# Attention PSUM banks re-divided (three score banks, one shared bank for maxima, denominators and output projection), projection issued in halves, and earlier starts for the expert phase

A Trainium2 kernel in raw Bass, reviewed for correctness before it was run.

## The reference

~~~python
import numpy as np
import jax
import jax.numpy as jnp
def _softmax(x, axis=-1):
    return jax.nn.softmax(x, axis=axis)
def _gelu(x):
    return jax.nn.gelu(x, approximate=True)
def _silu(x):
    return jax.nn.silu(x)
def _sigmoid(x):
    return jax.nn.sigmoid(x)
def _layernorm(x, axis=-1, eps=1e-05):
    m = jnp.mean(x, axis=axis, keepdims=True)
    v = jnp.var(x, axis=axis, keepdims=True)
    return (x - m) / jnp.sqrt(v + eps)
def _scatter_add(tgt, idx, src, axis=0):
    return tgt.at[idx].add(src)
def _segment_sum(src, seg, n):
    return jax.ops.segment_sum(src, seg, n)
kernel_name = 'mk_flamingo_gated_d2_seqx_r4_cd4c29'
def setup_inputs(seed: int=0):
    np.random.seed(seed)
    _w = jnp.asarray
    def _rec_inputs():
        import jax
        import jax.numpy as jnp
        _rk = jax.random.key(seed)
        x = -0.0002928 + 1 * jax.random.normal(jax.random.fold_in(_rk, 1), (1, 2048, 256), jnp.float32)
        _lenS = 2048 - jax.random.randint(jax.random.fold_in(_rk, 7), (1,), 0, max(1, 2048 // 4) + 1, jnp.int32)
        _lenS2 = 1601 - jax.random.randint(jax.random.fold_in(_rk, 8), (1,), 0, max(1, 1601 // 4) + 1, jnp.int32)
        _ctx_1024P = jax.random.normal(jax.random.fold_in(_rk, 11), (1, 16, 256), jnp.float32)
        _ctx_1024c = jax.random.dirichlet(jax.random.fold_in(_rk, 511), 0.3 * jnp.ones((16,), jnp.float32), (1, 1601))
        _ctx_1024t = jnp.einsum('bsk,bkd->bsd', _ctx_1024c, _ctx_1024P)
        _ctx_1024t = _ctx_1024t * jax.lax.rsqrt(jnp.mean(jnp.square(_ctx_1024t)) + 1e-12) * 0.953939
        ctx_1024 = -1.39393e-06 + 0.999914 * (_ctx_1024t + 0.3 * jax.random.normal(jax.random.fold_in(_rk, 611), (1, 1601, 256), jnp.float32))
        _g = jax.random.normal(jax.random.fold_in(_rk, 9001), (2, 2), jnp.float32)
        _g = jnp.sign(_g) * jnp.maximum(jnp.abs(_g), 1.0) + (_g == 0) * 1.0
        g_xattn = _g[0]
        g_ffn = _g[1]
        return (x, ctx_1024, g_xattn, g_ffn)
    x, ctx_1024, g_xattn, g_ffn = _rec_inputs()
    def _L0_xattn_setup():
        import jax, jax.numpy as jnp
        import numpy as np
        import math
        EMBED = 256
        HEADS = 16
        HEAD_DIM = EMBED // HEADS
        def alibi_slopes(heads: int) -> jnp.ndarray:
            return jnp.asarray([2.0 ** (-8.0 * (h + 1) / heads) for h in range(heads)], dtype=jnp.float32)
        key = jax.random.key(seed)
        ks = jax.random.split(key, 8)
        B, Nq, Nk = (2, 512, 512)
        s = 0.02
        return {'query': jax.random.normal(ks[0], (B, Nq, EMBED), jnp.float32), 'kv': jax.random.normal(ks[1], (B, Nk, EMBED), jnp.float32), 'Wq': jax.random.normal(ks[2], (EMBED, EMBED), jnp.float32) * s, 'bq': jnp.zeros((EMBED,), jnp.float32), 'Wkv': jax.random.normal(ks[3], (EMBED, 2 * EMBED), jnp.float32) * s, 'bkv': jnp.zeros((2 * EMBED,), jnp.float32), 'Wo': jax.random.normal(ks[4], (EMBED, EMBED), jnp.float32) * s, 'bo': jnp.zeros((EMBED,), jnp.float32)}
    _L0_xattn_all = _L0_xattn_setup()
    _L0_xattn_in = {k: v for k, v in _L0_xattn_all.items() if k in ('Wq', 'bq', 'Wkv', 'bkv', 'Wo', 'bo')}
    del _L0_xattn_all
    def _L0_ffn_setup():
        import jax, jax.numpy as jnp
        import numpy as np
        BLOCK_SIZE = 32
        FP6_E2M3_MAX = 7.5
        def _build_fp6_e2m3_grid():
            vals = set()
            for bits in range(64):
                s = bits >> 5 & 1
                e = bits >> 3 & 3
                m = bits & 7
                v = m / 8.0 if e == 0 else (1.0 + m / 8.0) * 2.0 ** (e - 1)
                vals.add(-v if s else v)
            return np.array(sorted(vals), dtype=np.float32)
        _GRID = jnp.asarray(_build_fp6_e2m3_grid())
        def _nearest_on_grid(x, grid):
            idx = jnp.clip(jnp.searchsorted(grid, x), 0, grid.shape[0] - 1)
            idx_lo = jnp.maximum(idx - 1, 0)
            v_hi = grid[idx]
            v_lo = grid[idx_lo]
            return jnp.where(jnp.abs(x - v_lo) <= jnp.abs(x - v_hi), v_lo, v_hi)
        def _mx_quantize(t, eps=1e-30):
            rows, K = t.shape
            blocks = t.reshape(rows, K // BLOCK_SIZE, BLOCK_SIZE)
            scales = jnp.maximum(jnp.max(jnp.abs(blocks), axis=-1) / FP6_E2M3_MAX, eps)
            q = _nearest_on_grid(blocks / scales[..., None], _GRID)
            return (q, scales)
        key = jax.random.key(seed)
        k1, k2, k3 = jax.random.split(key, 3)
        x = jax.random.normal(k1, (8, 2048, 256), dtype=jnp.float32)
        weight = jax.random.normal(k2, (256, 256), dtype=jnp.float32) * 0.02
        bias = jax.random.normal(k3, (256,), dtype=jnp.float32) * 0.02
        return {'x': x, 'weight': weight, 'bias': bias}
    _L0_ffn_all = _L0_ffn_setup()
    _L0_ffn_in = {k: v for k, v in _L0_ffn_all.items() if k in ('weight', 'bias')}
    del _L0_ffn_all
    def _L1_xattn_setup():
        import jax, jax.numpy as jnp
        import numpy as np
        HIDDEN = 256
        HEADS = 16
        HEAD_DIM = 64
        key = jax.random.key(seed)
        ks = jax.random.split(key, 7)
        B, Q, K = (2, 512, 1024)
        s = 1.0 / np.sqrt(HIDDEN)
        return {'query': jax.random.normal(ks[0], (B, Q, HIDDEN), dtype=jnp.float32), 'key': jax.random.normal(ks[1], (B, K, HIDDEN), dtype=jnp.float32), 'value': jax.random.normal(ks[2], (B, K, HIDDEN), dtype=jnp.float32), 'w_q': jax.random.normal(ks[3], (HIDDEN, HEADS * HEAD_DIM), dtype=jnp.float32) * s, 'w_k': jax.random.normal(ks[4], (HIDDEN, HEADS * HEAD_DIM), dtype=jnp.float32) * s, 'w_v': jax.random.normal(ks[5], (HIDDEN, HEADS * HEAD_DIM), dtype=jnp.float32) * s, 'w_o': jax.random.normal(ks[6], (HEADS * HEAD_DIM, HIDDEN), dtype=jnp.float32) * s}
    _L1_xattn_all = _L1_xattn_setup()
    _L1_xattn_in = {k: v for k, v in _L1_xattn_all.items() if k in ('w_q', 'w_k', 'w_v', 'w_o')}
    del _L1_xattn_all
    def _L1_ffn_setup():
        import jax, jax.numpy as jnp
        import numpy as np
        HIDDEN = 256
        NUM_EXPERTS = 8
        TOP_K = 2
        key = jax.random.key(seed)
        k_x, k_r, k_w1, k_w2 = jax.random.split(key, 4)
        x = jax.random.normal(k_x, (4, 512, HIDDEN), dtype=jnp.float32)
        router_w = jax.random.normal(k_r, (NUM_EXPERTS, HIDDEN), dtype=jnp.float32) * HIDDEN ** (-0.5)
        w1 = jax.random.normal(k_w1, (NUM_EXPERTS, HIDDEN, 2 * HIDDEN), dtype=jnp.float32) * HIDDEN ** (-0.5)
        w2 = jax.random.normal(k_w2, (NUM_EXPERTS, 2 * HIDDEN, HIDDEN), dtype=jnp.float32) * (2 * HIDDEN) ** (-0.5)
        return {'x': x, 'router_w': router_w, 'w1': w1, 'w2': w2}
    _L1_ffn_all = _L1_ffn_setup()
    _L1_ffn_in = {k: v for k, v in _L1_ffn_all.items() if k in ('router_w', 'w1', 'w2')}
    del _L1_ffn_all
    return {'x': x, 'ctx_1024': ctx_1024, 'g_xattn': g_xattn, 'g_ffn': g_ffn, 'L0_xattn_Wq': _L0_xattn_in['Wq'], 'L0_xattn_bq': _L0_xattn_in['bq'], 'L0_xattn_Wkv': _L0_xattn_in['Wkv'], 'L0_xattn_bkv': _L0_xattn_in['bkv'], 'L0_xattn_Wo': _L0_xattn_in['Wo'], 'L0_xattn_bo': _L0_xattn_in['bo'], 'L0_ffn_weight': _L0_ffn_in['weight'], 'L0_ffn_bias': _L0_ffn_in['bias'], 'L1_xattn_w_q': _L1_xattn_in['w_q'], 'L1_xattn_w_k': _L1_xattn_in['w_k'], 'L1_xattn_w_v': _L1_xattn_in['w_v'], 'L1_xattn_w_o': _L1_xattn_in['w_o'], 'L1_ffn_router_w': _L1_ffn_in['router_w'], 'L1_ffn_w1': _L1_ffn_in['w1'], 'L1_ffn_w2': _L1_ffn_in['w2']}
def reference(x, ctx_1024, g_xattn, g_ffn, L0_xattn_Wq, L0_xattn_bq, L0_xattn_Wkv, L0_xattn_bkv, L0_xattn_Wo, L0_xattn_bo, L0_ffn_weight, L0_ffn_bias, L1_xattn_w_q, L1_xattn_w_k, L1_xattn_w_v, L1_xattn_w_o, L1_ffn_router_w, L1_ffn_w1, L1_ffn_w2):
    import jax
    import jax.numpy as jnp
    def _L0_xattn_ref(query, kv, Wq, bq, Wkv, bkv, Wo, bo):
        import jax, jax.numpy as jnp
        import numpy as np
        import math
        EMBED = 256
        HEADS = 16
        HEAD_DIM = EMBED // HEADS
        def alibi_slopes(heads: int) -> jnp.ndarray:
            return jnp.asarray([2.0 ** (-8.0 * (h + 1) / heads) for h in range(heads)], dtype=jnp.float32)
        B, Nq, E = query.shape
        Nk = kv.shape[1]
        H, D = (HEADS, HEAD_DIM)
        q = query @ Wq + bq
        kvp = kv @ Wkv + bkv
        k, v = jnp.split(kvp, 2, axis=-1)
        q = q.reshape(B, Nq, H, D).transpose(0, 2, 1, 3)
        k = k.reshape(B, Nk, H, D).transpose(0, 2, 1, 3)
        v = v.reshape(B, Nk, H, D).transpose(0, 2, 1, 3)
        slopes = alibi_slopes(H)
        rel = jnp.abs(jnp.arange(Nk)[None, :] - jnp.arange(Nq)[:, None] - (Nk - Nq))
        bias = -slopes[:, None, None] * rel.astype(jnp.float32)
        scale = 1.0 / math.sqrt(D)
        scores = jnp.einsum('bhqd,bhkd->bhqk', q, k) * scale + bias[None]
        attn = jax.nn.softmax(scores, axis=-1)
        out = jnp.einsum('bhqk,bhkd->bhqd', attn, v)
        out = out.transpose(0, 2, 1, 3).reshape(B, Nq, E)
        return out @ Wo + bo
    def _L0_ffn_ref(x, weight, bias):
        import jax, jax.numpy as jnp
        import numpy as np
        BLOCK_SIZE = 32
        FP6_E2M3_MAX = 7.5
        def _build_fp6_e2m3_grid():
            vals = set()
            for bits in range(64):
                s = bits >> 5 & 1
                e = bits >> 3 & 3
                m = bits & 7
                v = m / 8.0 if e == 0 else (1.0 + m / 8.0) * 2.0 ** (e - 1)
                vals.add(-v if s else v)
            return np.array(sorted(vals), dtype=np.float32)
        _GRID = jnp.asarray(_build_fp6_e2m3_grid())
        def _nearest_on_grid(x, grid):
            idx = jnp.clip(jnp.searchsorted(grid, x), 0, grid.shape[0] - 1)
            idx_lo = jnp.maximum(idx - 1, 0)
            v_hi = grid[idx]
            v_lo = grid[idx_lo]
            return jnp.where(jnp.abs(x - v_lo) <= jnp.abs(x - v_hi), v_lo, v_hi)
        def _mx_quantize(t, eps=1e-30):
            rows, K = t.shape
            blocks = t.reshape(rows, K // BLOCK_SIZE, BLOCK_SIZE)
            scales = jnp.maximum(jnp.max(jnp.abs(blocks), axis=-1) / FP6_E2M3_MAX, eps)
            q = _nearest_on_grid(blocks / scales[..., None], _GRID)
            return (q, scales)
        batch_shape = x.shape[:-1]
        in_features = x.shape[-1]
        x2 = x.astype(jnp.float32).reshape(-1, in_features)
        w2 = weight.astype(jnp.float32)
        xq, xs = _mx_quantize(x2)
        wq, ws = _mx_quantize(w2)
        xd = (xq * xs[..., None]).reshape(x2.shape)
        wd = (wq * ws[..., None]).reshape(w2.shape)
        out = xd @ wd.T + bias
        return out.reshape(*batch_shape, -1)
    def _L1_xattn_ref(query, key, value, w_q, w_k, w_v, w_o):
        import jax, jax.numpy as jnp
        import numpy as np
        HIDDEN = 256
        HEADS = 16
        HEAD_DIM = 64
        B, Q, _ = query.shape
        Kl = key.shape[1]
        scale = HEAD_DIM ** (-0.5)
        q = (query @ w_q).reshape(B, Q, HEADS, HEAD_DIM).transpose(0, 2, 1, 3)
        k = (key @ w_k).reshape(B, Kl, HEADS, HEAD_DIM).transpose(0, 2, 1, 3)
        v = (value @ w_v).reshape(B, Kl, HEADS, HEAD_DIM).transpose(0, 2, 1, 3)
        scores = jnp.einsum('bhqd,bhkd->bhqk', q, k) * scale
        attn = jax.nn.softmax(scores, axis=-1)
        out = jnp.einsum('bhqk,bhkd->bhqd', attn, v)
        out = out.transpose(0, 2, 1, 3).reshape(B, Q, HEADS * HEAD_DIM)
        return out @ w_o
    def _L1_ffn_ref(x, router_w, w1, w2):
        import jax, jax.numpy as jnp
        import numpy as np
        HIDDEN = 256
        NUM_EXPERTS = 8
        TOP_K = 2
        bsz, seq, hidden = x.shape
        tokens = x.reshape(-1, hidden)
        logits = tokens @ router_w.T
        topk_vals, topk_idx = jax.lax.top_k(logits, TOP_K)
        weights = jax.nn.softmax(topk_vals, axis=-1)
        h = jnp.einsum('td,edf->etf', tokens, w1)
        h = jax.nn.gelu(h, approximate=False)
        out_all = jnp.einsum('etf,efd->etd', h, w2)
        out_ted = jnp.transpose(out_all, (1, 0, 2))
        gathered = jnp.take_along_axis(out_ted, topk_idx[:, :, None], axis=1)
        output = jnp.sum(weights[:, :, None] * gathered, axis=1)
        return output.reshape(bsz, seq, hidden)
    x = x + jnp.tanh(g_xattn[0]) * _L0_xattn_ref(_layernorm(x, axis=-1), ctx_1024, L0_xattn_Wq, L0_xattn_bq, L0_xattn_Wkv, L0_xattn_bkv, L0_xattn_Wo, L0_xattn_bo)
    x = x + jnp.tanh(g_ffn[0]) * _L0_ffn_ref(_layernorm(x, axis=-1), L0_ffn_weight, L0_ffn_bias)
    x = x + jnp.tanh(g_xattn[1]) * _L1_xattn_ref(_layernorm(x, axis=-1), ctx_1024, ctx_1024, L1_xattn_w_q, L1_xattn_w_k, L1_xattn_w_v, L1_xattn_w_o)
    x = x + jnp.tanh(g_ffn[1]) * _L1_ffn_ref(_layernorm(x, axis=-1), L1_ffn_router_w, L1_ffn_w1, L1_ffn_w2)
    return x
_drawn_inputs = setup_inputs
def setup_inputs(seed=0):
    import zlib
    import numpy as np
    out = dict(_drawn_inputs(seed))
    spreads = {'g_ffn': (-1.0, 0.6),
     'L0_xattn_bq': (0.0, 0.8),
     'L0_xattn_bkv': (0.0, 0.1),
     'L0_xattn_bo': (0.0, 0.1)}
    factors = {'L0_xattn_Wq': 8.0, 'L0_ffn_bias': 2.941}
    for name, (base, spread) in spreads.items():
        noise = np.random.default_rng([zlib.crc32(name.encode()), seed]).standard_normal(out[name].shape)
        drawn = base * np.exp(spread * noise) if base else spread * noise
        out[name] = jnp.asarray(drawn.astype(out[name].dtype))
    for name, factor in factors.items():
        out[name] = (out[name] * factor).astype(out[name].dtype)
    return out
~~~

## The kernel before

This version passed the check below.

Parts that the change does not touch are left out, as marked.

~~~python
from contextlib import ExitStack
import concourse.bass as bass
from concourse import mybir
from concourse.alu_op_type import AluOpType as ALU
F32, F16, BF16, U32 = mybir.dt.float32, mybir.dt.float16, mybir.dt.bfloat16, mybir.dt.uint32
I32 = mybir.dt.int32
ACT = mybir.ActivationFunctionType
AX = mybir.AxisListType
T = 2048
E = 256
C = 1601
H = 16
P = 128
NT = T // P
NB = T // 512
KT = -(-C // P)
KLAST = C - (KT - 1) * P
KC = E // P
NEXP = 8
FF = 512
EPS = 1e-5
REL = C - T
TAB0 = (KT - 1) * P - REL
TABW = TAB0 + C - REL + 8 & ~7
WINW = C + 3 * P
CHUNKS = [(0, 401), (401, 400), (801, 400), (1201, 400)]
NCH = len(CHUNKS)
SMALL = 9 * 16
PR = 13
PIECES = [(0, 6), (6, KT - 1), (KT - 1, KT)]
WSCALE = 256.0
RECS = 8
LAG = 3
ROOT_HALF = 0.70710678
class Layer:
    def __init__(self, n, group, dim, scale):
# ... lines 37 to 40 left out
        self.groups = H // group
        self.iters = self.groups * NB
        self.units = KT * group
        self.slot = P // group
        self.chunks = group * 4 * NCH
        self.chunk_units = self.units - (8 if n == 0 else 6)
        self.turn_at = self.units - (6 if n == 0 else 4)
        self.den_at = 8 if n == 0 else 4
        self.rec_step = 5 if n == 0 else 2
        self.wo_at = 50 if n == 0 else 23
        self.loads = 16 * (14 if n == 0 else 7)
        self.adds = (KT - 2) * group
def keys(t):
    return P if t < KT - 1 else KLAST
def side(t, qb):
    if t * P - (512 * qb + 511) - REL >= 0:
        return 1
    return -1 if t * P + keys(t) - 1 - 512 * qb - REL <= 0 else 0
SIDE = [max((1, -1), key=lambda sign: sum(side(t, qb) == sign for t in range(KT))) for qb in range(NB)]
ROW0, NROWS = 96, 6
MID = C // 2
def chunk_plan(L, block):
# ... lines 63 to 65 left out
    for u in range(L.chunk_units):
        done.append(done[-1] + cost(u))
        done.append(done[-1] + (1 if L.n == 0 else 2))
    at = [L.chunks * d // done[-1] for d in done] + [L.chunks] * (2 * (L.units - L.chunk_units))
    return [range(a, b) for a, b in zip(at, at[1:])]
def flamingo_gated_two_layer_kernel(nc, x, ctx, g_xattn, g_ffn, wq0, bq0, wkv0, bkv0, wo0, bo0, fw, fb,
# ... lines 72 to 75 left out
    with es:
        def sb(name, shape, dt):
            return es.enter_context(nc.sbuf_tensor(name, shape, dt))
        def sem(name):
            return es.enter_context(nc.semaphore(name))
        X = sb("X", [P, NT, E], F32)
        XT = sb("XT", [P, KC, T], F32)
        CT = sb("CT", [P, KC, C + 7], F32)
        KS = sb("KS", [P, 2, 4, KT * P], F16)
        QS = sb("QS", [P, 2, 4, T], F16)
        QM = sb("QM", [P, 2, 4, T], BF16)
        PB = sb("PB", [P, PR, 512], F32)
        WOG = sb("WOG", [P, 2, E], F32)
        TAB = sb("TAB", [P, 3, TABW], F16)
        OO = sb("OO", [P, 2, 512], F32)
        ACC = sb("ACC", [P, 2, 512], F32)
        IDF = sb("IDF", [P, P], F32)
        IDH = sb("IDH", [P, 10, P], F16)
        SEL = sb("SEL", [P, P], F32)
        ONES = sb("ONES", [P, P], F32)
        WQ = sb("WQ", [P, 2, KC, P], F32)
        WK = sb("WK", [P, 2, KC, P], F32)
        MX = sb("MX", [P, 4, 4, NCH], F32)
        MN = sb("MN", [P, 4, 4], F32)
        MS = sb("MS", [P, 4, P], F16)
        SLOPE4 = sb("SLOPE4", [P, H], F32)
        STAT = sb("STAT", [P, NT, 6], F32)
        MV = sb("MV", [P, NT, 2], F32)
        VE = sb("VE", [P, NT], F32)
        SD = sb("SD", [P, NT], F32)
        RS = sb("RS", [P, NT], F32)
        NW = sb("NW", [P, NT], F32)
        GATE = sb("GATE", [P, 4], F32)
        GRAW = sb("GRAW", [P, 4], F32)
        BQ = sb("BQ", [P, KC, 2], F32)
        BK = sb("BK", [P, KC], F32)
        QSC = sb("QSC", [P, KC], F32)
        ROWS = sb("ROWS", [1, 3 * E], F32)
        RT = sb("RT", [P, KC, NEXP], F32)
        TW = sb("TW", [P, 4, NT], F32)
        IOT = sb("IOT", [P, NEXP], F32)
        BANK = [es.enter_context(nc.psum_tensor(f"bank{i}", [P, 512], F32)) for i in range(8)]
        XTf = XT[:, :, :].rearrange("p k t -> p (k t)")
        VG = XTf[:, 0:KT * P].rearrange("p (t c) -> p t c", c=P)
        WIN = XTf[:, KT * P:KT * P + (WINW + 1) // 2].bitcast(F16)
        REC = XTf[:, 3400:3912]
        JUNK = [XTf[:, 2700 + 204 * i:2904 + 204 * i].bitcast(BF16) for i in range(3)]
        Y = PB[:, 0:8, :].rearrange("p a c -> p (a c)").rearrange("p (i e) -> p i e", e=E)
        VST = PB[:, 8:12, :].rearrange("p a c -> p (a c)").rearrange("p (s c) -> p s c", s=2)
        QMf = QM[:, :, :, :].rearrange("p a b c -> p (a b c)")
        CX = QMf.bitcast(F32)[:, 0:KT * E].rearrange("p (i e) -> p i e", e=E)
        STG = QMf.bitcast(F16).rearrange("p (s n c) -> p s n c", s=2, n=4)
        QZ = [QMf.bitcast(F32)[:, i * NT * E:(i + 1) * NT * E].rearrange("p (i e) -> p i e", e=E) for i in range(2)]
        STM = [OO[:, :, :].rearrange("p a c -> p (a c)").bitcast(BF16),
# ... lines 130 to 132 left out
        FW = KSf[:, 0:KC * E].rearrange("p (i e) -> p i e", e=E)
        FZ = [KSf[:, (1 + i) * KC * E:(2 + i) * KC * E].rearrange("p (i e) -> p i e", e=E) for i in range(2)]
        FWT = KSf[:, 3 * KC * E:4 * KC * E].rearrange("p (k o) -> p k o", k=KC)
        STK = KSf[:, 2048:2048 + 2 * KT * P].bitcast(F16).rearrange("p (s n c) -> p s n c", s=2, n=2)
        KF = KSf[:, 2048 + 2 * KT * P:2048 + 2 * KT * P + 1024].rearrange("p (s c) -> p s c", s=2)
        W1S = [KSf[:, i * 1024:(i + 1) * 1024].rearrange("p (k f) -> p k f", k=KC) for i in range(2)]
        W2S = [KSf[:, (2 + i) * 1024:(3 + i) * 1024].rearrange("p (k f) -> p k f", k=4) for i in range(2)]
        HT = [QSf[:, i * 2048:(i + 1) * 2048].rearrange("p (f t) -> p f t", f=4) for i in range(2)]
        QSh = QSf[:, 4096:8192].bitcast(F16)
        HH, HL = ([QSh[:, (2 * n + i) * 2048:(2 * n + i + 1) * 2048].rearrange("p (f t) -> p f t", f=4) for i in range(2)]
                  for n in range(2))
        QMh = QMf.bitcast(F16)
        XH, XL = (QMh[:, n * KC * T:(n + 1) * KC * T].rearrange("p (k t) -> p k t", k=KC) for n in range(2))
# ... lines 146 to 148 left out
        DIST, FAR = QSf[:, 0:TABW], QSf[:, 4096:4096 + TABW]
        WV0 = PB[:, 12, :].rearrange("p (k f) -> p k f", k=KC)
        WV = QSf[:, 0:KC * 1024].rearrange("p (k f) -> p k f", k=KC)
        TABf = TAB[:, :, :].rearrange("p a c -> p (a c)").bitcast(F32)
        wide = lambda i: TABf[:, i * NT * NEXP:(i + 1) * NT * NEXP].rearrange("p (i e) -> p i e", e=NEXP)
        LG, TOP, TIX = wide(0), wide(1), wide(2).bitcast(U32)
        HOT = [wide(3), wide(4)]
        BS = [wide(5), wide(6)]
        GE = TABf[:, 7 * NT * NEXP:8 * NT * NEXP].rearrange("p (e i) -> p e i", i=NT)
        def scratch(name, shape, dt):
            return nc.dram_tensor(name, shape, dt, kind="Internal").ap()
        QH_D = [scratch("qh0", (E, T), F16), scratch("qh1", (1024, T), F16)]
        QL_D = [scratch("ql0", (E, T), F16), scratch("ql1", (1024, T), F16)]
        QM_D = scratch("qm0", (E, T), BF16)
        KH_D = [scratch("kh0", (E, C), F16), scratch("kh1", (1024, C), F16)]
        KL_D = [scratch("kl0", (E, C), F16), scratch("kl1", (1024, C), F16)]
        V_D = [scratch("v0", (KT * P, 512), F32), scratch("v1", (KT * P, 1024), F32)]
        MBANK = BANK[0:3]
        SBANK = BANK[3:5]
        OBANK = BANK[5]
        EBANK = BANK[6:8]
        x_loaded, ctx_loaded, small_loaded = sem("x_loaded"), sem("ctx_loaded"), sem("small_loaded")
        identity, distances = sem("identity"), sem("distances")
        far = sem("far")
        consts = sem("consts")
        tables = sem("tables")
        gates = sem("gates")
# ... lines 176 to 234 left out
        def split(n):
            return n // 4, n % 4, (n // 4) % 2
        def ge(eng, s, n, per, off):
            if isinstance(n, int) and n * per + off <= 0:
                return
# ... lines 240 to 242 left out
        def _(sp):
# ... lines 244 to 265 left out
            def store_values(l, n, par):
                kr = keys(n)
                ge(sp, v_evac[l], n, 1 + l, 1 + l)
                w = 512 if l == 0 else 1024
                sp.dma_start(V_D[l][n * P:n * P + kr, :], VST[0:kr, par, 0:w]).then_inc(v_out[l][par], 16)
            def load_stacks(l, g, par):
                L = (L0, L1)[l]
# ... lines 273 to 304 left out
            def load_values(l, g):
                L = (L0, L1)[l]
                for i, (t0, t1) in enumerate(PIECES):
                    if not (isinstance(g, int) and g == 0):
                        sp.wait_ge(pv_done[l], (g * NB - 1) * L.units + t1 * L.group)
                        sp.sem_inc(sp_passed, 1)
                    if t1 < KT:
# ... lines 312 to 315 left out
            def attention_loads(l):
                L = (L0, L1)[l]
# ... lines 318 to 320 left out
                def next_group(g, par):
                    load_values(l, g - 1)
                    sp.wait_ge(wo_done[l], 2 * NB * (g - 1))
                    sp.sem_inc(sp_passed, 1)
                    load_stacks(l, g, par)
# ... lines 326 to 347 left out
            attention_loads(0)
            sp.wait_ge(pv_done[0], L0.iters * L0.units)
            load(FW[:, :, :], fw.rearrange("(i p) e -> p i e", p=P), fw_loaded)
            load(WV[:, :, :], wv1.rearrange("(k p) n -> p k n", p=P), wv_loaded[1])
# ... lines 352 to 374 left out
                    load_stacks(1, k - 1, k - 1)
            for par in range(2):
                sp.wait_ge(st_out[1][par], 4 * 32)
                sp.wait_ge(v_out[1][par], 16 * (7 - par))
            attention_loads(1)
            sp.wait_ge(pv_done[1], L1.iters * L1.units)
            sp.wait_ge(x_added[1], 2 * L1.iters)
            def expert(e, par):
                load(W1S[par], w1[e].rearrange("(k p) f -> p k f", p=P) if isinstance(e, int)
                     else w1[bass.ds(e, 1)].rearrange("o (k p) f -> p (o k) f", p=P), w1_ld[par])
                load(W2S[par], w2[e].rearrange("(k p) f -> p k f", p=P) if isinstance(e, int)
                     else w2[bass.ds(e, 1)].rearrange("o (k p) f -> p (o k) f", p=P), w1_ld[par])
            expert(0, 0)
# ... lines 388 to 397 left out
        def _(pool):
# ... lines 399 to 406 left out
            nc.gpsimd.iota(DIST, pattern=[[1, TABW]], base=-TAB0, channel_multiplier=-1,
                           allow_small_or_imprecise_dtypes=True).then_inc(distances, 1)
            for k in range(KC):
                inv = lambda j: 2.0 ** ((8 * k + j + 1) / 2) / 4
                q = QSC[:, k:k + 1]
                plink(nc.gpsimd.memset(q, inv(7)))
                for j in range(7, 0, -1):
                    plink(nc.gpsimd.affine_select(out=q, in_=q, compare_op=ALU.is_ge, fill=inv(j - 1),
                                                  base=-16 * j, pattern=[[0, 1]], channel_multiplier=1))
            nc.gpsimd.memset(ONES[:, :], 1.0).then_inc(consts, 1)
            plink(nc.gpsimd.memset(SEL[:, :], 0.0))
            nc.gpsimd.memset(WOG[:, :, :], 0.0).then_inc(consts, 1)
            nc.gpsimd.memset(MS[:, :, :], 0.0).then_inc(consts, 1)
            nc.gpsimd.affine_select(out=SEL[:, :].rearrange("p (h c) -> p h c", c=32),
                                    in_=SEL[:, :].rearrange("p (h c) -> p h c", c=32),
                                    compare_op=ALU.not_equal, fill=1.0, base=-L0.dim,
                                    pattern=[[-32, 4], [0, 32]], channel_multiplier=1).then_inc(consts, 1)
            nc.gpsimd.iota(IOT[:, :], pattern=[[1, NEXP]], base=0, channel_multiplier=0,
                           allow_small_or_imprecise_dtypes=True).then_inc(consts, 1)
            pool.wait_ge(tables, 3)
            nc.gpsimd.tensor_tensor(out=TAB[:, 2, :], in0=DIST, in1=TAB[:, 1, :], op=ALU.subtract).then_inc(tables, 1)
# ... lines 428 to 475 left out
            def sums(n):
                for t in range(2, KT):
                    kr = keys(t)
                    for h in range(2):
                        u = 2 * t + h
                        pool.wait_ge(exp_done[1], L1.units * n + u + 1)
                        if t == 2:
                            pool.wait_ge(acc_begun, 2 * n + h + 1)
                        else:
                            pool.wait_ge(p_added, L1.adds * n + 2 * (t - 3) + h + 1)
                        nc.gpsimd.tensor_tensor(out=ACC[0:kr, h, :], in0=ACC[0:kr, h, :], in1=PB[0:kr, u % PR, :],
                                                op=ALU.add).then_inc(p_added, 1)
# ... lines 488 to 510 left out
        def _(act):
# ... lines 512 to 525 left out
            act.wait_ge(small_loaded, SMALL)
            nc.scalar.activation(GATE[:, :], GRAW[:, :], ACT.Tanh).then_inc(gates, 1)
            def take_transposes(stage, dst, n, even):
                for j in range(n):
                    if (j % 2 == 0) == even:
                        act.wait_ge(tp_done[stage], j + 1)
                        d, w = dst(j)
                        nc.scalar.activation(d, BANK[j % 4][:, 0:w], ACT.Copy).then_inc(tp_evac_a[stage], 1)
            def ctx_dst(j):
                k, b = j & 1, j >> 1
# ... lines 536 to 543 left out
            def take_values(l, tiles):
                w = E if l == 0 else 512
                for n in tiles:
# ... lines 547 to 549 left out
                    for j in range(1 + l):
# ... lines 551 to 553 left out
                        if l == 0:
                            nc.scalar.activation(VST[0:kr, par, 0:512].rearrange("p (h c) -> p h c", c=32)[:, :, 0:16],
                                                 src.rearrange("p (h c) -> p h c", c=16), ACT.Copy).then_inc(v_evac[l], 1)
                        else:
                            nc.scalar.activation(VST[0:kr, par, 512 * j:512 * j + 512], src, ACT.Copy).then_inc(v_evac[l], 1)
            def high_parts(l, m, par):
                for j in range(8 if l == 0 else 4):
# ... lines 561 to 570 left out
                    else:
                        nc.scalar.activation(dst, BANK[4 * par + j][:, :], ACT.Copy).then_inc(hi_done[l], 1)
            def keys_high(m):
                par = m & 1
                if m >= 2:
                    act.wait_ge(k_out[par], 32 * (m // 2))
                for j in range(4):
                    w = min(512, C - 512 * j)
                    act.wait_ge(kj_done, 4 * m + j + 1)
                    nc.scalar.activation(STK[:, par, 0, 512 * j:512 * j + w], BANK[4 + j][:, 0:w],
                                         ACT.Copy).then_inc(k_evac, 1)
                    if 4 * m + j >= 2:
                        act.wait_ge(k_low, 4 * m + j - 1)
                    nc.scalar.activation(KF[:, j & 1, 0:w], BANK[4 + j][:, 0:w], ACT.Copy).then_inc(k_evac, 1)
            def m_row_of(l, nt, h):
                g, qb, par = split(nt)
                if h == 0:
                    act.wait_ge(m_turned[l], nt + 1)
                slot = h if l == 0 else 2 * h + 1
                nc.scalar.activation(QS[64:65, par, slot, bass.ds(qb * 512, 512)],
                                     EBANK[1][32 * h:32 * h + 1, :], ACT.Copy).then_inc(m_row[l], 1)
            def attend(l, n, last):
                L = (L0, L1)[l]
                first = isinstance(n, int) and n == 0
                for u in range(L.units):
                    if u == LAG and not first:
                        take_output(l, n - 1)
                    t, h = divmod(u, L.group)
                    kr = keys(t)
                    act.wait_ge(scored[l], L.units * n + u + 1)
                    if not (first and u < PR):
                        act.wait_ge(pv_done[l], L.units * n + u - PR + 1)
                        if l == 1:
                            pt, ph = divmod(u - PR if u >= PR else u - PR + L.units, 2)
                            back = 0 if u >= PR else 1
                            if pt < 2:
                                act.wait_ge(acc_begun, 2 * n + ph + 1 - 2 * back)
                            else:
                                act.wait_ge(p_added, L.adds * n + 2 * (pt - 2) + ph + 1 - L.adds * back)
                    nc.scalar.activation(PB[0:kr, u % PR, :], SBANK[u % 2][0:kr, :], ACT.Exp,
                                         scale=L.scale).then_inc(exp_done[l], 1)
                    if not last and L.turn_at < u <= L.turn_at + L.group:
                        m_row_of(l, n + 1, u - L.turn_at - 1)
            def take_output(l, e):
                act.wait_ge(pv_done[l], (L0, L1)[l].units * (e + 1))
                ge(act, on_done[l], e, 1, 0)
                nc.scalar.activation(OO[:, 0, :], OBANK[:, :], ACT.Copy).then_inc(osb_done[l], 1)
            def attention(l):
                L = (L0, L1)[l]
                for h in range(L.group):
                    m_row_of(l, 0, h)
                attend(l, 0, False)
                with act.Fori(1, L.iters - 1) as n:
                    attend(l, n, False)
                attend(l, L.iters - 1, True)
                take_output(l, L.iters - 1)
            take_transposes(ctx_t, ctx_dst, 8, True)
            act.wait_ge(vst_const, 1)
            take_values(0, range(8))
# ... lines 630 to 659 left out
            for b in range(4):
                for k in range(KC):
                    at = slice(512 * b, 512 * b + 512)
                    nc.scalar.activation(XH[:, k, at], XT[:, k, at], ACT.Copy).then_inc(x_high, 1)
            act.wait_ge(e_in, 1)
            nc.scalar.activation(TW[:, 1, :], TW[:, 0, :], ACT.Exp).then_inc(e_out, 1)
            def gelus(e):
                for b in range(4):
# ... lines 668 to 679 left out
        def _(dve):
# ... lines 681 to 732 left out
            for m in range(9):
                nc.vector.tensor_scalar(IDH[:, m, :], IDF[:, :], 4.0 * 2.0 ** -m, None, ALU.mult)
            nc.vector.tensor_copy(IDH[:, 9, :], IDF[:, :]).then_inc(tables, 1)
            for h in range(H):
                nc.vector.memset(SLOPE4[:, h:h + 1], 4.0 * 2.0 ** (-(h + 1) / 2))
# ... lines 738 to 762 left out
            def chunk_max(l, nt, c):
                L = (L0, L1)[l]
# ... lines 765 to 779 left out
            def negate_max(l, nt):
                L = (L0, L1)[l]
                g, qb, par = split(nt)
                dve.wait_ge(mx_reduced[l], L.chunks * (nt + 1))
                ge(dve, m_turned[l], nt, 1, 0)
                cols = MS[:, :, 0:32 * L.group:32].rearrange("p i h -> p h i")
                mx = MX[:, 0:L.group, :, :]
                if l == 0:
                    nc.vector.tensor_reduce(MN[:, :, :], mx, axis=AX.X, op=ALU.max, negate=True).then_inc(mn_ready, 1)
                    dve.wait_ge(mn_ready, nt + 1)
                    s4 = SLOPE4[:, bass.ds(4 * g, 4)].unsqueeze(2).broadcast_to([P, 4, 4])
                    nc.vector.tensor_tensor(cols, MN[:, :, :], s4, ALU.mult).then_inc(m_neg[l], 1)
                else:
                    nc.vector.tensor_reduce(cols, mx, axis=AX.X, op=ALU.max, negate=True).then_inc(m_neg[l], 1)
            def reciprocal_piece(l, e, i):
                if i == 0:
                    dve.wait_ge(den_done[l], e + 1)
                w = 512 // RECS
                at = slice(w * i, w * i + w)
                nc.vector.reciprocal(REC[:, at], EBANK[0][:, at]).then_inc(rec_done[l], 1)
            def divide(l, e):
                dve.wait_ge(rec_done[l], RECS * (e + 1))
                dve.wait_ge(osb_done[l], e + 1)
                nc.vector.tensor_tensor(OO[:, 1, :], OO[:, 0, :], REC[:, :], ALU.mult).then_inc(on_done[l], 1)
            def add_heads(l, e, j):
                g, qb, par = split(e)
                dve.wait_ge(wo_done[l], 2 * e + j + 1)
                ge(dve, x_added[l], e, 2, j)
                xs = X[:, :, :].rearrange("p i e -> p (i e)")[:, bass.ds(qb * 1024 + 512 * j, 512)]
                nc.vector.scalar_tensor_tensor(out=xs, in0=EBANK[j][:, :], scalar=GATE[:, l:l + 1], in1=xs,
                                               op0=ALU.mult, op1=ALU.add).then_inc(x_added[l], 1)
            def finish(l, e):
                for i in range(RECS):
                    reciprocal_piece(l, e, i)
                divide(l, e)
                for j in range(2):
                    add_heads(l, e, j)
            def begin_sum(n, h):
                dve.wait_ge(exp_done[1], L1.units * n + 3 + h)
                if h == 0:
                    ge(dve, den_done[1], n, 1, 0)
                nc.vector.tensor_tensor(ACC[:, h, :], PB[:, h, :], PB[:, 2 + h, :], ALU.add).then_inc(acc_begun, 1)
            def step(l, n, first, last):
                L = (L0, L1)[l]
                den, wo = L.den_at, L.wo_at
                for c in range(L.chunks):
                    if l == 1 and c in (den + 1, den + 2):
                        begin_sum(n, c - den - 1)
                    if not last:
                        chunk_max(l, n + 1, c)
                    if not first:
                        if c in range(den, den + L.rec_step * RECS, L.rec_step):
                            reciprocal_piece(l, n - 1, (c - den) // L.rec_step)
                        if c == den + L.rec_step * (RECS - 1) + 1:
                            divide(l, n - 1)
                        if c in (wo, wo + 1):
                            add_heads(l, n - 1, c - wo)
                if not last:
                    negate_max(l, n + 1)
            def attention(l):
                L = (L0, L1)[l]
                for c in range(L.chunks):
                    chunk_max(l, 0, c)
                negate_max(l, 0)
                step(l, 0, True, False)
                with dve.Fori(1, L.iters - 1) as n:
                    step(l, n, False, False)
                step(l, L.iters - 1, False, True)
                finish(l, L.iters - 1)
            take_transposes(ctx_t, 8, ctx_dst)
            dve.wait_ge(x_loaded, 16)
# ... lines 851 to 863 left out
            quantise(FW, FZ[0], FZ[1], KC, fw_q)
            dve.wait_ge(x_added[0], 2 * L0.iters)
            normalise(1)
            dve.wait_ge(y_ready[1], NT)
# ... lines 868 to 883 left out
            attention(1)
            dve.wait_ge(x_added[1], 2 * L1.iters)
            normalise(3)
            take_transposes(3, 8, xt_dst)
            dve.wait_ge(lg_done, 1)
            link(nc.vector.tensor_copy(LG[:, :, :].rearrange("p i e -> p (i e)"), BANK[7][:, 0:NT * NEXP]))
            for b in range(4):
                for k in range(KC):
                    dve.wait_ge(x_high, 2 * b + k + 1)
                    at = slice(512 * b, 512 * b + 512)
                    nc.vector.tensor_tensor(XL[:, k, at], XT[:, k, at], XH[:, k, at], ALU.subtract).then_inc(x_low, 1)
            for i in range(NT):
                nc.vector.max(TOP[:, i, :], LG[:, i, :]).then_inc(top_done, 1)
            dve.wait_ge(top_done, NT)
            for i in range(NT):
# ... lines 899 to 922 left out
            def combine(e, b):
                for i in range(4):
# ... lines 925 to 932 left out
                    if i % 2:
                        ins.then_inc(mo_added, 1)
            def expert(e, first):
                for b in range(4):
                    hidden_low(e, b)
# ... lines 938 to 947 left out
        def _(pe):
            mm = nc.tensor.matmul
            def turn(stage, n, fill, first):
                for j in range(n):
                    if j >= 4:
# ... lines 953 to 1022 left out
            def chunk(l, nt, c):
                L = (L0, L1)[l]
# ... lines 1025 to 1027 left out
                if c == 0:
                    pe.wait_ge(stack_ld[l], L.loads * (g + 1))
                ge(pe, mx_reduced[l], nt, L.chunks, max(c - 2, 0))
                at = bass.ds(qb * 512 + P * i, P)
                lhs, rhs = (QM[:, par, h, at], KS[:, par, h, k0:k0 + w]) if l == 0 else \
                    (QS[:, par, 2 * h, at], KS[:, par, 2 * h, k0:k0 + w])
                mm(MBANK[c % 3][:, 0:w], lhs, rhs, start=True, stop=True).then_inc(mx_scored[l], 1)
            def turn_maxima(l, nt):
                pe.wait_ge(m_neg[l], nt + 1)
                ge(pe, x_added[l], nt - 1, 2, 0)
                for i in range(4):
                    last = mm(EBANK[1][:, P * i:P * i + P], MS[:, i, :], IDH[:, 9, :], start=True, stop=True)
                last.then_inc(m_turned[l], 1)
            def score(l, n, u, block):
                L = (L0, L1)[l]
                g, qb, par = split(n)
                t, h = divmod(u, L.group)
                kr = keys(t)
                ge(pe, exp_done[l], n, L.units, u - 1)
                if u == 0:
                    pe.wait_ge(m_row[l], L.group * (n + 1))
                o = SBANK[u % 2][0:kr, :]
                kt, qs = slice(t * P, t * P + kr), bass.ds(qb * 512, 512)
                if l == 0 and side(t, block) == SIDE[block]:
                    last = mm(o, KS[:, par, h, kt], QS[:, par, h, qs], start=True, stop=True)
                elif l == 0:
                    mm(o, KS[0:ROW0, par, h, kt], QS[0:ROW0, par, h, qs], start=True, stop=False)
                    m = 2 * g + (h + 1) // 2
                    at = slice(block * 512 + TAB0 + REL - t * P, block * 512 + TAB0 + REL - t * P + 512)
                    for half in ((0,) if h & 1 else (1, 2)):
                        last = mm(o, IDH[:, m, 0:kr], TAB[:, half, at], start=False, stop=half != 1)
                else:
                    mm(o, KS[:, par, 2 * h, kt], QS[:, par, 2 * h, qs], start=True, stop=False)
                    last = mm(o, KS[:, par, 2 * h + 1, kt], QS[:, par, 2 * h + 1, qs], start=False, stop=True)
                last.then_inc(scored[l], 1)
            def weigh(l, n, u):
                L = (L0, L1)[l]
                g, qb, par = split(n)
                t, h = divmod(u, L.group)
                kr = keys(t)
                pe.wait_ge(exp_done[l], L.units * n + u + 1)
                if u == 0:
                    ge(pe, osb_done[l], n, 1, 0)
                for i, (t0, t1) in enumerate(PIECES):
                    if t == t0 and h == 0:
                        pe.wait_ge(vg_ld[l][i], 16 * (g + 1))
                s = slice(L.slot * h, L.slot * h + L.slot)
                mm(OBANK[s, :], VG[0:kr, t, s], PB[0:kr, u % PR, :], start=t == 0, stop=t == KT - 1).then_inc(pv_done[l], 1)
            def denominators(l, e):
                ge(pe, x_added[l], e, 2, 0)
                if l == 0:
                    pe.wait_ge(osb_done[l], e + 1)
                    last = mm(EBANK[0][:, :], SEL[:, :], OO[:, 0, :], start=True, stop=True)
                else:
                    pe.wait_ge(p_added, L1.adds * (e + 1))
                    for h in range(2):
                        last = mm(EBANK[0][64 * h:64 * h + 64, :], ONES[:, 0:64], ACC[:, h, :], start=True, stop=True)
                last.then_inc(den_done[l], 1)
            def output(l, e):
                g, qb, par = split(e)
                pe.wait_ge(on_done[l], e + 1)
                for i in range(4):
                    last = mm(EBANK[i >> 1][:, E * (i & 1):E * (i & 1) + E], OO[:, 1, P * i:P * i + P], WOG[:, par, :],
                              start=True, stop=True)
                    if i & 1:
                        last.then_inc(wo_done[l], 1)
            def step(l, n, first, last, block=None):
                L = (L0, L1)[l]
                chunks_at = chunk_plan(L, block)
                def other_work(half):
                    for c in chunks_at[half]:
                        if not first and c == L.den_at:
                            denominators(l, n - 1)
                        if not first and c == L.wo_at - 1:
                            output(l, n - 1)
                        if not last:
                            chunk(l, n + 1, c)
                for u in range(L.units):
                    score(l, n, u, block)
                    other_work(2 * u)
                    if u == L.turn_at and not last:
                        turn_maxima(l, n + 1)
                    if u >= LAG:
                        weigh(l, n, u - LAG)
                    elif not first:
                        weigh(l, n - 1, L.units + u - LAG)
                    other_work(2 * u + 1)
            def attention(l):
                L = (L0, L1)[l]
# ... lines 1117 to 1119 left out
                if l == 0:
                    step(0, 0, True, False, 0)
                    with pe.Fori(0, L.groups - 1) as k:
                        for j in range(1, NB + 1):
                            step(0, NB * k + j, False, False, j % NB)
                    for j in range(1, NB):
                        step(0, L.iters - NB + j, False, j == NB - 1, j)
                else:
                    step(l, 0, True, False)
                    with pe.Fori(1, L.iters - 1) as n:
                        step(l, n, False, False)
                    step(l, L.iters - 1, False, True)
                for u in range(L.units - LAG, L.units):
                    weigh(l, L.iters - 1, u)
                denominators(l, L.iters - 1)
                output(l, L.iters - 1)
            pe.wait_ge(ctx_loaded, 32)
            pe.wait_ge(identity, 1)
            turn(ctx_t, 8, ctx_bank, None)
            turned(ctx_t)
            pe.wait_ge(consts, 5)
            pe.wait_ge(small_loaded, SMALL)
# ... lines 1142 to 1146 left out
            for s, c in ((hi_done[0], 8), (lo_done[0], 8), (qm_done, 4)):
                pe.wait_ge(s, c * KC)
            mm(BANK[7][:, 0:E], ONES[0:1, :], ROWS[0:1, E:2 * E], start=True, stop=True).then_inc(bo_done, 1)
            pe.wait_ge(bo_added, 1)
            pe.wait_ge(tables, 4)
            attention(0)
            pe.wait_ge(x_added[0], 2 * L0.iters)
            values(1)
            pe.wait_ge(fw_q, 1)
# ... lines 1156 to 1185 left out
            attention(1)
            pe.wait_ge(x_added[1], 2 * L1.iters)
            turn(3, 8, token_bank(y_ready[3]), None)
            turned(3)
            for i in range(NT):
                for k in range(KC):
                    last = mm(BANK[7][:, NEXP * i:NEXP * i + NEXP], XT[:, k, i * P:i * P + P], RT[:, k, :],
                              start=k == 0, stop=k == KC - 1)
            last.then_inc(lg_done, 1)
            def up(e, b, pair, par):
                if b == 0:
                    pe.wait_ge(w_split, 4 * (e + 1))
                for f in range(4):
                    i = 4 * b + f
                    ge(pe, h_act, e, 32, 2 * (i - 3))
                    at = slice(512 * b, 512 * b + 512)
                    for k in range(KC):
                        for w, x in ((W1H, XH), (W1H, XL), (W1L, XH)):
                            last = mm(BANK[i % 4][:, :], w[par][:, k, f * P:f * P + P], x[:, k, at],
                                      start=k == 0 and w is W1H and x is XH, stop=k == KC - 1 and w is W1L)
                    last.then_inc(h_mm, 1)
            def down(e, b, par):
                for i in range(4):
# ... lines 1209 to 1211 left out
                    if i % 2 == 0:
                        ge(pe, mo_added, e, 8, 2 * b + i // 2 - 3)
                    for f in range(4):
                        for h, w in ((HH, W2H), (HL, W2H), (HH, W2L)):
                            last = mm(BANK[4 + (2 * b + i // 2) % 4][:, E * (i & 1):E * (i & 1) + E],
                                      h[b & 1][:, f, P * i:P * i + P], w[par][:, f, :],
                                      start=f == 0 and h is HH and w is W2H, stop=f == 3 and w is W2L)
                    if i % 2:
                        last.then_inc(mo_done, 1)
            def expert(e, pair, par, first):
                for b in range(4):
                    up(e, b, pair, par)
                    if b:
                        down(e, b - 1, par)
                    elif not first:
                        down(e - 1, 3, 1 - par)
            pe.wait_ge(x_high, 8)
            pe.wait_ge(x_low, 8)
            for par in range(2):
                expert(par, 0, par, par == 0)
            with pe.Fori(1, NEXP // 2) as k:
                for par in range(2):
                    expert(2 * k + par, k, par, False)
            down(NEXP - 1, 3, 1)
_INS = ['x', 'ctx_1024', 'g_xattn', 'g_ffn', 'L0_xattn_Wq', 'L0_xattn_bq', 'L0_xattn_Wkv', 'L0_xattn_bkv',
# ... lines 1237 to 1260 left out
def kernel(**inputs):
# ... lines 1262 to 1266 left out
    for name in _INS:
        a = np.ascontiguousarray(inputs[name])
        arrays[f"in_{name}"] = a
        args.append(nc.dram_tensor(f"in_{name}", a.shape, mybir.dt.from_np(a.dtype), kind="ExternalInput").ap())
    out = nc.dram_tensor("out", (1, T, E), F32, kind="ExternalOutput").ap()
    rows = {"key_rows": key_rows(), "query_rows": query_rows()}
    for name, a in rows.items():
        arrays[name] = a
        args.append(nc.dram_tensor(name, a.shape, F16, kind="ExternalInput").ap())
# ... lines 1276 to 1279 left out
~~~

## The change

The change gives the score matmuls a third PSUM bank so that TensorE can run one unit further ahead of the exponentials on ScalarE. The bank comes from folding the two `EBANK` banks into one, so the output projection is issued in two halves through that bank, with `wo_at` naming a slot for each half. Around the expert phase, the first weight load no longer waits for the last residual add. The first expert waits for its split activations block by block instead of all at once.

~~~diff
--- before.py
+++ after.py
@@ -46,9 +46,9 @@
         self.chunk_units = self.units - (8 if n == 0 else 6)
         self.turn_at = self.units - (6 if n == 0 else 4)
         self.den_at = 8 if n == 0 else 4
         self.rec_step = 5 if n == 0 else 2
-        self.wo_at = 50 if n == 0 else 23
+        self.wo_at = (48, 52) if n == 0 else (22, 25)
         self.loads = 16 * (14 if n == 0 else 7)
         self.adds = (KT - 2) * group
 def keys(t):
     return P if t < KT - 1 else KLAST
@@ -163,11 +163,11 @@
         KH_D = [scratch("kh0", (E, C), F16), scratch("kh1", (1024, C), F16)]
         KL_D = [scratch("kl0", (E, C), F16), scratch("kl1", (1024, C), F16)]
         V_D = [scratch("v0", (KT * P, 512), F32), scratch("v1", (KT * P, 1024), F32)]
         MBANK = BANK[0:3]
-        SBANK = BANK[3:5]
-        OBANK = BANK[5]
-        EBANK = BANK[6:8]
+        SBANK = BANK[3:6]
+        OBANK = BANK[6]
+        EBANK = BANK[7]
         x_loaded, ctx_loaded, small_loaded = sem("x_loaded"), sem("ctx_loaded"), sem("small_loaded")
         identity, distances = sem("identity"), sem("distances")
         far = sem("far")
         consts = sem("consts")
@@ -377,9 +377,8 @@
                 sp.wait_ge(st_out[1][par], 4 * 32)
                 sp.wait_ge(v_out[1][par], 16 * (7 - par))
             attention_loads(1)
             sp.wait_ge(pv_done[1], L1.iters * L1.units)
-            sp.wait_ge(x_added[1], 2 * L1.iters)
             def expert(e, par):
                 load(W1S[par], w1[e].rearrange("(k p) f -> p k f", p=P) if isinstance(e, int)
                      else w1[bass.ds(e, 1)].rearrange("o (k p) f -> p (o k) f", p=P), w1_ld[par])
                 load(W2S[par], w2[e].rearrange("(k p) f -> p k f", p=P) if isinstance(e, int)
@@ -587,9 +586,9 @@
                 if h == 0:
                     act.wait_ge(m_turned[l], nt + 1)
                 slot = h if l == 0 else 2 * h + 1
                 nc.scalar.activation(QS[64:65, par, slot, bass.ds(qb * 512, 512)],
-                                     EBANK[1][32 * h:32 * h + 1, :], ACT.Copy).then_inc(m_row[l], 1)
+                                     EBANK[32 * h:32 * h + 1, :], ACT.Copy).then_inc(m_row[l], 1)
             def attend(l, n, last):
                 L = (L0, L1)[l]
                 first = isinstance(n, int) and n == 0
                 for u in range(L.units):
@@ -606,9 +605,9 @@
                             if pt < 2:
                                 act.wait_ge(acc_begun, 2 * n + ph + 1 - 2 * back)
                             else:
                                 act.wait_ge(p_added, L.adds * n + 2 * (pt - 2) + ph + 1 - L.adds * back)
-                    nc.scalar.activation(PB[0:kr, u % PR, :], SBANK[u % 2][0:kr, :], ACT.Exp,
+                    nc.scalar.activation(PB[0:kr, u % PR, :], SBANK[u % 3][0:kr, :], ACT.Exp,
                                          scale=L.scale).then_inc(exp_done[l], 1)
                     if not last and L.turn_at < u <= L.turn_at + L.group:
                         m_row_of(l, n + 1, u - L.turn_at - 1)
             def take_output(l, e):
@@ -795,9 +794,9 @@
                 if i == 0:
                     dve.wait_ge(den_done[l], e + 1)
                 w = 512 // RECS
                 at = slice(w * i, w * i + w)
-                nc.vector.reciprocal(REC[:, at], EBANK[0][:, at]).then_inc(rec_done[l], 1)
+                nc.vector.reciprocal(REC[:, at], EBANK[:, at]).then_inc(rec_done[l], 1)
             def divide(l, e):
                 dve.wait_ge(rec_done[l], RECS * (e + 1))
                 dve.wait_ge(osb_done[l], e + 1)
                 nc.vector.tensor_tensor(OO[:, 1, :], OO[:, 0, :], REC[:, :], ALU.mult).then_inc(on_done[l], 1)
@@ -805,9 +804,9 @@
                 g, qb, par = split(e)
                 dve.wait_ge(wo_done[l], 2 * e + j + 1)
                 ge(dve, x_added[l], e, 2, j)
                 xs = X[:, :, :].rearrange("p i e -> p (i e)")[:, bass.ds(qb * 1024 + 512 * j, 512)]
-                nc.vector.scalar_tensor_tensor(out=xs, in0=EBANK[j][:, :], scalar=GATE[:, l:l + 1], in1=xs,
+                nc.vector.scalar_tensor_tensor(out=xs, in0=EBANK[:, :], scalar=GATE[:, l:l + 1], in1=xs,
                                                op0=ALU.mult, op1=ALU.add).then_inc(x_added[l], 1)
             def finish(l, e):
                 for i in range(RECS):
                     reciprocal_piece(l, e, i)
@@ -831,10 +830,10 @@
                         if c in range(den, den + L.rec_step * RECS, L.rec_step):
                             reciprocal_piece(l, n - 1, (c - den) // L.rec_step)
                         if c == den + L.rec_step * (RECS - 1) + 1:
                             divide(l, n - 1)
-                        if c in (wo, wo + 1):
-                            add_heads(l, n - 1, c - wo)
+                        if c in wo:
+                            add_heads(l, n - 1, wo.index(c))
                 if not last:
                     negate_max(l, n + 1)
             def attention(l):
                 L = (L0, L1)[l]
@@ -1035,19 +1034,19 @@
             def turn_maxima(l, nt):
                 pe.wait_ge(m_neg[l], nt + 1)
                 ge(pe, x_added[l], nt - 1, 2, 0)
                 for i in range(4):
-                    last = mm(EBANK[1][:, P * i:P * i + P], MS[:, i, :], IDH[:, 9, :], start=True, stop=True)
+                    last = mm(EBANK[:, P * i:P * i + P], MS[:, i, :], IDH[:, 9, :], start=True, stop=True)
                 last.then_inc(m_turned[l], 1)
             def score(l, n, u, block):
                 L = (L0, L1)[l]
                 g, qb, par = split(n)
                 t, h = divmod(u, L.group)
                 kr = keys(t)
-                ge(pe, exp_done[l], n, L.units, u - 1)
+                ge(pe, exp_done[l], n, L.units, max(u - 2, 0))
                 if u == 0:
                     pe.wait_ge(m_row[l], L.group * (n + 1))
-                o = SBANK[u % 2][0:kr, :]
+                o = SBANK[u % 3][0:kr, :]
                 kt, qs = slice(t * P, t * P + kr), bass.ds(qb * 512, 512)
                 if l == 0 and side(t, block) == SIDE[block]:
                     last = mm(o, KS[:, par, h, kt], QS[:, par, h, qs], start=True, stop=True)
                 elif l == 0:
@@ -1076,31 +1075,33 @@
             def denominators(l, e):
                 ge(pe, x_added[l], e, 2, 0)
                 if l == 0:
                     pe.wait_ge(osb_done[l], e + 1)
-                    last = mm(EBANK[0][:, :], SEL[:, :], OO[:, 0, :], start=True, stop=True)
+                    last = mm(EBANK[:, :], SEL[:, :], OO[:, 0, :], start=True, stop=True)
                 else:
                     pe.wait_ge(p_added, L1.adds * (e + 1))
                     for h in range(2):
-                        last = mm(EBANK[0][64 * h:64 * h + 64, :], ONES[:, 0:64], ACC[:, h, :], start=True, stop=True)
+                        last = mm(EBANK[64 * h:64 * h + 64, :], ONES[:, 0:64], ACC[:, h, :], start=True, stop=True)
                 last.then_inc(den_done[l], 1)
-            def output(l, e):
+            def output(l, e, j):
                 g, qb, par = split(e)
-                pe.wait_ge(on_done[l], e + 1)
-                for i in range(4):
-                    last = mm(EBANK[i >> 1][:, E * (i & 1):E * (i & 1) + E], OO[:, 1, P * i:P * i + P], WOG[:, par, :],
+                if j == 0:
+                    pe.wait_ge(on_done[l], e + 1)
+                else:
+                    pe.wait_ge(x_added[l], 2 * e + 1)
+                for i in range(2):
+                    last = mm(EBANK[:, E * i:E * i + E], OO[:, 1, P * (2 * j + i):P * (2 * j + i) + P], WOG[:, par, :],
                               start=True, stop=True)
-                    if i & 1:
-                        last.then_inc(wo_done[l], 1)
+                last.then_inc(wo_done[l], 1)
             def step(l, n, first, last, block=None):
                 L = (L0, L1)[l]
                 chunks_at = chunk_plan(L, block)
                 def other_work(half):
                     for c in chunks_at[half]:
                         if not first and c == L.den_at:
                             denominators(l, n - 1)
-                        if not first and c == L.wo_at - 1:
-                            output(l, n - 1)
+                        if not first and c + 1 in L.wo_at:
+                            output(l, n - 1, L.wo_at.index(c + 1))
                         if not last:
                             chunk(l, n + 1, c)
                 for u in range(L.units):
                     score(l, n, u, block)
@@ -1131,9 +1132,10 @@
                     step(l, L.iters - 1, False, True)
                 for u in range(L.units - LAG, L.units):
                     weigh(l, L.iters - 1, u)
                 denominators(l, L.iters - 1)
-                output(l, L.iters - 1)
+                for j in range(2):
+                    output(l, L.iters - 1, j)
             pe.wait_ge(ctx_loaded, 32)
             pe.wait_ge(identity, 1)
             turn(ctx_t, 8, ctx_bank, None)
             turned(ctx_t)
@@ -1194,8 +1196,11 @@
             last.then_inc(lg_done, 1)
             def up(e, b, pair, par):
                 if b == 0:
                     pe.wait_ge(w_split, 4 * (e + 1))
+                if isinstance(e, int) and e == 0:
+                    pe.wait_ge(x_high, 2 * b + 2)
+                    pe.wait_ge(x_low, 2 * b + 2)
                 for f in range(4):
                     i = 4 * b + f
                     ge(pe, h_act, e, 32, 2 * (i - 3))
                     at = slice(512 * b, 512 * b + 512)
@@ -1224,10 +1229,8 @@
                     if b:
                         down(e, b - 1, par)
                     elif not first:
                         down(e - 1, 3, 1 - par)
-            pe.wait_ge(x_high, 8)
-            pe.wait_ge(x_low, 8)
             for par in range(2):
                 expert(par, 0, par, par == 0)
             with pe.Fori(1, NEXP // 2) as k:
                 for par in range(2):
~~~

## The check

The check is the build for the chip, then a run in the instruction-level simulator with its race detector on. The run must end, and the outputs must be finite and agree with the reference within bounds. The ways it can end:

A. it passes
B. a data race: two accesses to the same memory (SBUF, PSUM or DRAM) that nothing orders, a PSUM bank conflict among them
C. a semaphore race: a wait that different increments can meet, or an increment or clear that is not ordered with a wait and can change what the wait sees
D. deadlock or hang: instructions wait on each other for ever, whether the build finds the cycle, the simulator stops, or the run times out
E. NaN or inf turns up in an output or on the way
F. wrong values: finite, but they differ from the reference by more than the check allows
G. a read of memory that was never written or still holds another tile's data, or an access out of bounds
H. the build refuses the kernel: no space, an operand or instruction that the hardware rules do not allow, or a check of the builder such as low-precision accumulation
I. the chip stops the program with an error

## The review, before the run

**The single `EBANK` (bank 7).** This place carries the most risk. In step n it holds, in turn, denominators(n-1), output half 0, output half 1 and turned maxima(n+1).
- Maxima to denominators: ScalarE reads the maxima in `m_row_of`. The next write is `denominators` in the following step. `score` at u = 0 already made TensorE wait `m_row[l] >= group*(n+1)`, so every such read is finished.
- Denominators to half 0: `output(..., 0)` waits `on_done >= e+1`. `divide` raises that only after `rec_done >= RECS*(e+1)`, so all eight reciprocal reads are over.
- Half 0 to half 1: the new `pe.wait_ge(x_added[l], 2 * e + 1)` is exactly `add_heads(e, 0)`.
- Half 1 to maxima: `turn_maxima(n+1)` waits `x_added >= 2n`, which is both adds of e = n-1.
- Half 1 to the final denominators: these wait `x_added >= 2*(iters-1)`.

No two engines meet in the bank, reads against reads included.

**Order of the new wait, and deadlock.**
- Layer 0: reciprocals are at c = 8..43, the divide at 44, TensorE outputs before chunks 47 and 51, and adds after `chunk_max` 48 and 52. The wait at 51 needs VectorE past chunk 48, which TensorE has already issued.
- Layer 1: reciprocals are at 4..18, the divide at 19, outputs at 21 and 24, and adds at 22 and 25. Chunks 22 and 23 are issued before the wait at 24.
- Chunks end at unit 44 of 52 and 20 of 26, before `turn_at` (46 and 22).
- The last step has no chunks, but both engines still walk c in the same order. The tail issues both halves, and `finish` adds them in order.
- `wo_done` still rises by two per iteration, so the `WOG` reload wait `2 * NB * (g - 1)` keeps its meaning.

**Three score banks.** Bank u%3 was last used by unit u-3, so unit u needs `units*n + u-2` exponentials, which is the new offset. Neither 52 nor 26 is a multiple of three, so the rotation restarts at each step; in layer 0, unit 51 and the next unit 0 share bank 3. `max(u - 2, 0)` makes u = 0..2 wait for every exponential of the previous step, so the restart is safe. Those exponentials need no later TensorE work: slot reuse asks for `pv_done` up to units*n-13, and units*n-3 weighings are already issued. `SBANK[u % 3]` has the same index on both engines.

**Banks that changed role.** Bank 5 is now first written at score u = 2 and bank 6 at the first weigh. By then TensorE has waited on `m_neg` and `m_row`, which follow all projection work on VectorE and ScalarE. Layer 0 also waits for full counts of `hi_done`, `lo_done` and `qm_done`. The `OBANK` handshake through `osb_done` is unchanged.

**Dropped `x_added[1]` wait on the sync queue.** The first expert load writes `W1S` and `W2S` inside `KS`. In this layer's attention only chunk and score matmuls read `KS`, and all precede the last weigh, so `pv_done[1]` at 832 covers them. The `FW` load after layer 0 already relies on the same pattern. The least trusted point is the weight split this load releases, whose destination is in omitted lines. It needs about 8192 fp16 per partition. The attention tail touches only `OO`, `ACC`, `PB`, `WOG`, `REC`, `X` and small constants, and `PB` is excluded because `Y` already occupies it in this phase. The unused half of `QM` fits and is idle.

**Per-block activation waits.** Both producers loop b outside k, so `2 * b + 2` means both k slices of block b. Expert 1 follows block 3 of expert 0. `down` reaches bank 7 only after `x_low` has advanced, and VectorE copies `LG` out before any `x_low` increment. ScalarE and VectorE produce the slices without needing `up`, so there is no cycle.

**Shapes and numerics.** Half j uses columns `P * (2 * j + i)` of `OO` and `E * i` of the bank, matching the `512 * j` slice in `add_heads`. Each half's matmuls use `start=True` on disjoint columns with nothing accumulating across them. The arithmetic is unchanged.

Chances: A 90%, B 4%, C 1%, D 2%, E 0.5%, F 1%, G 0.5%, H 0.5%, I 0.5%.

Forecast: A

## The result

The version passed the check.

## Which parts matter

Each of these was run through the same check:

- the change without its part at lines 1039 to 1049 (from `last = mm(EBANK[1][:, P * i:P * i + P], MS[:, i, :], IDH[:, 9, :], sta`) of the kernel before: was refused by the build ("IndexError: too many indices for AP: access pattern is 1-dimensional, but 2 were indexed /   line 946, in flamingo_gated_two_layer_kernel: @block.tensor /   line 1154, in _: attention(0)")

## Why

The version passed the build, the simulator and its race detector. The orderings below are read from the code. The one run with a part left out tests none of them.

**Three score banks.** `score` writes `SBANK[u % 3]` and waits `ge(pe, exp_done[l], n, L.units, max(u - 2, 0))`. Inside a step, unit u reuses the bank of unit u-3, and u-2 finished exponentials cover that read.

At a step boundary the rotation restarts, because neither 52 nor 26 is a multiple of three. In layer 0, unit 0 takes the bank of the previous step's unit 51. In layer 1, unit 1 takes the bank of unit 25. The clamp makes both wait for all of the previous step's exponentials.

Without the clamp, layer 0 unit 0 would wait only through unit 49. The `m_row` wait would add only through unit 50, since the last `m_row_of` follows exponential 50. Unit 51 could still be read while its bank was overwritten. In layer 1, unit 1 would wait only through unit 24. Both cases are races (not run).

**One bank for four uses.** Per step, bank 7 carries denominators, half 0, half 1 and the next maxima.
- `denominators` comes after TensorE's `pe.wait_ge(m_row[l], L.group * (n + 1))`, which covers ScalarE's reads of the maxima.
- Half 0 waits `on_done`, which `divide` raises only after all eight reciprocals.
- Half 1 waits `pe.wait_ge(x_added[l], 2 * e + 1)`, the add of half 0. Without this wait, half 1 could overwrite half 0 during VectorE's read (not run).
- `turn_maxima(l, n + 1)` waits for `2 * n` adds, which is both halves of step n-1.

**The later read of `OO[:, 1]`.** Half 1 now reads `OO[:, 1]` later than before. The next `divide` writes it only after `rec_done`, which follows `den_done`. TensorE issues that next `denominators` after half 1, and its matmuls complete in order, as the Trainium skill page "TensorE: Matmul & The Clock Gate" states.

**The new wait cannot close a cycle.** In layer 0, TensorE's order is half 0, chunks 47 to 50, half 1, chunk 51. VectorE's order is `chunk_max` 48, add of half 0, `chunk_max` 49. At half 1 TensorE waits for the add, and that add needs half 0 and VectorE's work through chunk 48, all issued before half 1. In layer 1, half 1 comes before chunk 24 and the add comes after `chunk_max` 22.

With adjacent slots such as (48, 49), half 1 would stand before chunk 48 on TensorE. VectorE's first add stands after `chunk_max` 48. TensorE would wait for the add, and VectorE for chunk 48: a deadlock, provided `chunk_max`, whose body is left out, waits for its chunk (not run).

**Earlier expert start.** `pv_done[1]` at 32 × 26 = 832 follows every layer 1 matmul that reads `KS`, where `W1S` and `W2S` lie. Both producers loop b outside k, so `2 * b + 2` counts both slices of a block.

**What the evidence leaves open.** The left-out part held `turn_maxima`'s bank, the score wait and the score index together. The build stopped with an IndexError, since `EBANK` is now one bank and `EBANK[1]` has one dimension. It shows that `turn_maxima` needs the rename, and nothing about the clamp, the half 1 wait or the slot gap. Where the split weights lie is not printed; the passed check is the only evidence there.

## On a chip

The Trainium skill page "PSUM — Partial Sum Buffer" says that two engines in the same bank and quadrant at once raise an error and can corrupt data, so the chip relies on the same semaphore waits that the race detector accepted. Nothing shown gives a time, so whether the third score bank pays for the serialised projection is open.

## The review in hindsight

The forecast was right. Two steps decided it. The review worked out the bank rotation at the step boundary, with the collision of unit 51 and the next unit 0 and the clamp that covers it. It also placed half 1's new wait against the chunk order on both engines, which rules out the deadlock that the shared bank invites.

One gap is real. The review ordered the four uses of bank 7 in a step but did not follow half 1's source, `OO[:, 1]`, which is now read later, after half 0 has been added. The chain from half 1 to the next `denominators`, `rec_done` and `divide` closes it, and those lines are all printed.

Its least trusted point, the destination of the weight split, lies in lines left out, and it said so.

## What to carry to other kernels

When a ring of PSUM banks changes size, check the reuse wait at the loop boundary as well as inside the loop. If the trip's unit count is not a multiple of the ring, the restart can bring back a bank used fewer units ago. When two banks are folded into one, list the uses in order, find the wait between each pair, and place any new wait in the code order of every engine involved to look for a cycle. A build failure from an incomplete rename is no evidence about synchronisation.
